# A change to a kernel

A Trainium2 kernel in raw Bass. Each change is traced through the code before it is run; then its result is given, and at the end why.

## The inputs

From the reference program:

~~~python
kernel_name = 'mk_adj_resnorm_d1_adj_r2_e8f7cf'
~~~

The reference program's inputs, by name, type and shape:

~~~text
x: float32 [32, 256, 384]
adj: float32 [32, 256, 256]
L0_gnn_wq: float32 [384, 384]
L0_gnn_bq: float32 [384]
L0_gnn_wk: float32 [384, 384]
L0_gnn_bk: float32 [384]
L0_gnn_wv: float32 [384, 384]
L0_gnn_bv: float32 [384]
L0_gnn_wo: float32 [384, 384]
L0_gnn_bo: float32 [384]
L0_gnn_w1: float32 [384, 1536]
L0_gnn_b1: float32 [1536]
L0_gnn_w2: float32 [1536, 384]
L0_gnn_b2: float32 [384]
L0_gnn_alpha1: float32 [384]
L0_gnn_gamma1: float32 [384]
L0_gnn_alpha2: float32 [384]
L0_gnn_gamma2: float32 [384]
~~~

## The kernel

This version passes the check below. Parts that the changes do not touch are left out, as marked.

~~~python
from contextlib import ExitStack
import concourse.bass as bass
from concourse import mybir
F32 = mybir.dt.float32
F32R = mybir.dt.float32r
ALU = mybir.AluOpType
ACT = mybir.ActivationFunctionType
P = 128
RMS_EPS = 1e-6
LN_EPS = 1e-5
def resnorm_kernel(nc, x, x_t, adj, wq, bq, wk, bk, wv, bv, wo, bo, w1, b1, w2, b2,
                   alpha1, gamma1, alpha2, gamma2, out):
    B, N, D = x.shape
    F = w1.shape[1]
    H = 8
    DH = D // H
    NPAIR = H // 2
    PW = 64 + DH
    KT = D // P
    FT = F // P
    BPB = 2
    TB = BPB * N
    NT = TB // P
    QT = N // P
    NBLK = B // BPB
    STEPS = H * BPB
    LAST = STEPS + 3
    SCALE = float(DH) ** -0.5
    QK0, VP, QKP = 2, NT, 2 * (NPAIR - 1)
    PROJ = QK0 + VP + QKP
# ... lines 31 to 34 left out
    with ExitStack() as ctx:
        cursor = [nc.sbuf_base + (-nc.sbuf_base) % 64]
        def put(name, shape, dt=F32, at=None):
            size = 4
            for n in shape[1:]:
                size *= n
            if at is None:
                at = cursor[0]
                cursor[0] += size + (-size) % 32
            return nc.alloc_sbuf_tensor_at(name, shape, dt, offset=at)
        def sem(name):
            return ctx.enter_context(nc.semaphore(name))
        wq_h, wq_l, wk_h, wk_l = [put(n, [P, KT, NPAIR * PW], F32R) for n in ("wq_h", "wq_l", "wk_h", "wk_l")]
        wv_h, wv_l = put("wv_h", [P, KT, D], F32R), put("wv_l", [P, KT, D], F32R)
        wo_h, wo_l = put("wo_h", [P, NPAIR, D], F32R), put("wo_l", [P, NPAIR, D], F32R)
# ... lines 50 to 53 left out
        ident = put("ident", [P, P])
# ... lines 55 to 62 left out
        nadj = put("nadj", [P, NT, N])
        xt_raw = put("xt_raw", [P, KT, TB])
        xt_h, xt_l = put("xt_h", [P, KT, TB], F32R), put("xt_l", [P, KT, TB], F32R)
        xb = put("xb", [P, NT, D])
        xg = put("xg", [P, 2, D])
        x1 = put("x1", [P, NT, D])
        junk = put("junk", [P, D])
        qh0, ql0, kh0, kl0 = [put(n, [P, TB], F32R) for n in ("qh0", "ql0", "kh0", "kl0")]
        over_ctx = cursor[0]
        ctx_h, ctx_l = put("ctx_h", [P, NPAIR, TB], F32R), put("ctx_l", [P, NPAIR, TB], F32R)
        g_h = put("g_h", [P, 4, TB], F32R, at=over_ctx)
        g_l = put("g_l", [P, 4, TB], F32R, at=over_ctx + 4 * TB * 4)
        over_att = cursor[0]
        qh1, ql1, kh1, kl1 = [put(n, [P, TB], F32R) for n in ("qh1", "ql1", "kh1", "kl1")]
        prob = put("prob", [P, 3, QT * N])
        pt_h, pt_l = put("pt_h", [P, 2, TB], F32R), put("pt_l", [P, 2, TB], F32R)
        row = TB * 4
        x1t_h = put("x1t_h", [P, KT, TB], F32R, at=over_att)
        x1t_l = put("x1t_l", [P, KT, TB], F32R, at=over_att + KT * row)
        tnh = put("tnh", [P, 2, TB], at=over_att + 2 * KT * row)
        sil = put("sil", [P, 2, TB], at=over_att + (2 * KT + 2) * row)
        STAGE = 1536
        stage = [put(f"stage{n}", [P, STAGE], at=over_ctx + n * STAGE * 4) for n in range(6)]
        qh, ql, kh, kl = (qh0, qh1), (ql0, ql1), (kh0, kh1), (kl0, kl1)
        psum = ctx.enter_context(nc.psum_tensor("psum", [P, 8, 512], F32))
        PROJ_BANK, SCORE_BANK, PT_BANK, CTX_BANK = (0, 1), (2, 3), (4, 5), (6, 7)
        WO_BANK = (2, 3, 4, 5)
        X1T_BANK = (6, 7, 2)
        F1_BANK = (2, 3)
        F2_BANK = (4, 5, 6, 7)
        NCHUNK = 10
        w_in = [sem(f"w_in{n}") for n in range(NCHUNK)]
# ... lines 95 to 102 left out
        const_done = sem("const_done")
        ident_done = sem("ident_done")
        scaled = sem("scaled")
        wh_done = sem("wh_done")
        wl_done = sem("wl_done")
        proj_done = sem("proj_done")
        sc_done = sem("sc_done")
        pt_done = sem("pt_done")
        av_done = sem("av_done")
        wo_done = sem("wo_done")
        x1t_done = sem("x1t_done")
# ... lines 114 to 120 left out
        sq1_done = sem("sq1_done")
# ... lines 122 to 127 left out
        max_done = sem("max_done")
        rec_done = sem("rec_done")
        pt_lo = sem("pt_lo")
        ctx_lo = sem("ctx_lo")
        t1_done = sem("t1_done")
        x1_done = sem("x1_done")
        x1t_lo = sem("x1t_lo")
# ... lines 135 to 141 left out
        xt_done = sem("xt_done")
# ... lines 143 to 154 left out
        def since(eng, semaphore, count):
            if not (isinstance(count, int) and count <= 0):
                eng.wait_ge(semaphore, count)
        chunks = [("wq", 0), ("wk", 0), ("wv", 0), ("wo", 0)] + [("w1", k) for k in range(KT)] \
            + [("w2", k) for k in range(FT // 4)]
        assert len(chunks) == NCHUNK
        def stage_of(c):
            return stage[c % len(stage)]
        def chunk_parts(c):
            name, k = chunks[c]
            s = stage_of(c)
            if name in ("wq", "wk"):
                h, l = (wq_h, wq_l) if name == "wq" else (wk_h, wk_l)
                parts = []
                for kk in range(KT):
                    for a in range(2):
                        src = s[:, kk * D:(kk + 1) * D].rearrange("p (r a d) -> p r a d", r=NPAIR, a=2)[:, :, a, :]
                        dst = [w[:, kk, :].rearrange("p (r c) -> p r c", r=NPAIR)[:, :, 64 * a:64 * a + DH]
                               for w in (h, l)]
                        parts.append((src, *dst))
                return parts
            if name == "wv":
                return [(s[:, 0:KT * D].rearrange("p (k n) -> p k n", k=KT), wv_h[:, :, :], wv_l[:, :, :])]
            if name == "wo":
                v = s[:, 0:NPAIR * D].rearrange("p (r n) -> p r n", r=NPAIR)
                return [(v[64 * a:64 * a + DH], wo_h[64 * a:64 * a + DH, :, :], wo_l[64 * a:64 * a + DH, :, :])
                        for a in range(2)]
            if name == "w1":
                return [(s[:, 0:F], w1_h[:, k, :], w1_l[:, k, :])]
            v = s[:, 0:4 * D].rearrange("p (g n) -> p g n", g=4)
            return [(v, w2_h[:, 4 * k:4 * k + 4, :], w2_l[:, 4 * k:4 * k + 4, :])]
        pair_biases = [(bq, nbq), (bk, bkc), (bv, bvc)]
        NCONST = 2 * len(pair_biases) + 2 + 6
        block = ctx.enter_context(nc.Block())
        @block.sync
        def _(sp):
            def load_chunk(c):
                name, k = chunks[c]
                s = stage_of(c)
                if c >= len(stage):
                    sp.wait_ge(wl_done, c - len(stage) + 1)
                if name in ("wq", "wk", "wv"):
                    w = {"wq": wq, "wk": wk, "wv": wv}[name]
                    sp.dma_start(s[:, 0:KT * D].rearrange("p (k n) -> p k n", k=KT),
                                 w.rearrange("(k p) n -> p k n", p=P)).then_inc(w_in[c], 16)
                elif name == "wo":
                    v = s[:, 0:NPAIR * D].rearrange("p (r n) -> p r n", r=NPAIR)
                    src = wo.rearrange("(r a d) n -> a d r n", r=NPAIR, a=2)
                    for a in range(2):
                        sp.dma_start(v[64 * a:64 * a + DH], src[a]).then_inc(w_in[c], 16)
                elif name == "w1":
                    sp.dma_start(s[:, 0:F], w1[k * P:(k + 1) * P, :]).then_inc(w_in[c], 16)
                else:
                    sp.dma_start(s[:, 0:4 * D].rearrange("p (g n) -> p g n", g=4),
                                 w2[4 * k * P:4 * (k + 1) * P, :].rearrange("(g p) n -> p g n", p=P)
                                 ).then_inc(w_in[c], 16)
            def load_xt(i, k):
                sp.dma_start(xt_raw[:, k, :], x_t[k * P:(k + 1) * P, bass.ds(i * TB, TB)]).then_inc(xt_in[k], 16)
            def load_adj(i):
                sp.dma_start(nadj[:, :, :], adj_v[:, bass.ds(i * NT, NT), :]).then_inc(adj_in, 16)
            def load_x(dst, i, t, arrived):
                sp.dma_start(dst, xf[bass.ds(i * TB + t * P, P), :]).then_inc(arrived, 16)
            def loads_and_stores(i, tail, more):
                if tail:
                    j = i - 1
                    for t in range(NT):
                        if t < 2:
                            sp.wait_ge(w_done, j * NT + t + 1)
                            load_x(xg[:, t, :], j, t + 2, xg_in[t])
                    for t in range(NT):
                        sp.wait_ge(out_done, j * NT + t + 1)
                        sp.dma_start(outf[bass.ds(j * TB + t * P, P), :], x1[:, t, :]).then_inc(out_dma[t], 16)
                for t in range(NT):
                    since(sp, t1_done, i * NT - NT + t + 1)
                    load_x(xb[:, t, :], i, t, xb_in[t])
                if more:
                    for k in range(KT):
                        sp.wait_ge(xt_done, i * KT + k + 1)
                        load_xt(i + 1, k)
                    sp.wait_ge(max_done, i * (STEPS * QT) + STEPS * QT)
                    load_adj(i + 1)
                for t in range(2):
                    since(sp, w_done, i * NT - NT + t + 3)
                    load_x(xg[:, t, :], i, t, xg_in[t])
            load_chunk(0)
            load_chunk(1)
            for k in range(KT):
                load_xt(0, k)
            load_chunk(2)
            sp.wait_ge(zero_done, 1)
            for dram, tile in pair_biases:
                src = dram.rearrange("(r a d) -> a d r", r=NPAIR, a=2)
# ... lines 247 to 250 left out
            for tile, dram in ((bo_bc, bo), (gb2_bc, gamma1), (a1_bc, alpha1), (a2_bc, alpha2),
                               (g2_bc, gamma2), (junk, b2)):
                sp.dma_start(tile[:, :], dram.partition_broadcast(P)).then_inc(const_in, 16)
            load_adj(0)
            for c in range(3, NCHUNK):
                load_chunk(c)
            loads_and_stores(0, tail=False, more=True)
            with sp.Fori(1, NBLK - 1) as i:
# ... lines 259 to 270 left out
        def _(pool):
# ... lines 272 to 283 left out
            def normalise(i, s):
                pool.wait_ge(rec_done, i * STEPS + s + 1)
                pool.sem_inc(pool_past, 1)
                for q in range(QT):
                    c = s * QT + q
                    last = pool.tensor_scalar(prob[:, s % 3, q * N:(q + 1) * N], prob[:, s % 3, q * N:(q + 1) * N],
                                              rrec[:, c:c + 1], 0.0, ALU.mult, ALU.add)
                last.then_inc(prob_done, 1)
            def add_xb(i, t):
                pool.wait_ge(xb_in[t], i * 16 + 16)
                pool.tensor_tensor(xb[:, t, :], xb[:, t, :], bo_bc[:, :], ALU.add).then_inc(xb_done, 1)
# ... lines 295 to 303 left out
            def norm1_root(i, t):
                pool.wait_ge(sq1_done, i * NT + t + 1)
                rsqrt_mean(ss1, ms1, r1, t, RMS_EPS, ms1_done, r1_done, i * NT + t + 1)
# ... lines 307 to 321 left out
            def tail_step(j, s):
                if s == 0:
                    norm2_root(j, 0)
                if s == 1:
                    norm2_root(j, 1)
                    norm2_root(j, 2)
                if s == 2:
                    norm2_root(j, 3)
                if s in (4, 5):
                    add_xg(j, s - 2)
                if s in (3, 4, 6, 7):
                    layer_mean(j, {3: 0, 4: 1, 6: 2, 7: 3}[s])
                if s in (4, 5, 7, 8):
                    layer_root(j, {4: 0, 5: 1, 7: 2, 8: 3}[s])
            def work(i, tail, more):
                for s in range(STEPS):
                    if tail:
                        tail_step(i - 1, s)
                    if 9 <= s < 9 + NT and s < 13:
                        add_xb(i, s - 9)
                    if more and s in (13, 14, 15):
                        split_xt(i + 1, s - 13)
                    normalise(i, s)
                for t in range(NT):
                    norm1_root(i, t)
                for t in range(NT):
                    add_b2(i, t)
                if more:
                    negate_adj(i + 1)
                for t in range(2):
                    add_xg(i, t)
# ... lines 353 to 372 left out
                tail_step(NBLK - 1, s)
        @block.scalar
        def _(act):
            def proj_high(n, bank, dst, bias=None):
                act.wait_ge(proj_done, n + 1)
                src = psum[0:dst.shape[0], bank, 0:dst.shape[1]]
                if bias is None:
                    act.activation(dst, src, ACT.Copy).then_inc(proj_h, 1)
                else:
                    act.activation(dst, src, ACT.Identity, bias=bias).then_inc(proj_h, 1)
            def qk_high(i, p, which):
                n = i * PROJ + (which if p == 0 else QK0 + VP + 2 * (p - 1) + which)
                since(act, sc_done, i * STEPS + 4 * (p - 1))
                proj_high(n, PROJ_BANK[which], (qh, kh)[which][p % 2][0:PW, :], (nbq, bkc)[which][0:PW, p:p + 1])
            def v_high(i, t):
                since(act, av_done, i * STEPS)
                proj_high(i * PROJ + QK0 + t, PROJ_BANK[t % 2], v_h[:, t, :])
            def exponentials(i, s):
                for q in range(QT):
                    c = s * QT + q
                    act.wait_ge(max_done, i * (STEPS * QT) + c + 1)
                    part = prob[:, s % 3, q * N:(q + 1) * N]
                    act.activation(part, part, ACT.Exp, bias=nmax[:, c:c + 1], scale=-1.0,
                                   accum_out=rsum[:, c:c + 1]).then_inc(exp_done, 1)
            def pt_high(i, s):
                act.wait_ge(pt_done, i * STEPS + s + 1)
                since(act, av_done, i * STEPS + s - 1)
                act.activation(pt_h[:, s % 2, :], psum[:, PT_BANK[s % 2], :], ACT.Copy).then_inc(pt_hi, 1)
            def ctx_high(i, hd):
                p, a = hd // 2, hd % 2
                m = 64 if a == 0 else DH
                act.wait_ge(av_done, i * STEPS + 2 * hd + 2)
                act.activation(ctx_h[64 * a:64 * a + m, p, :], psum[0:m, CTX_BANK[hd % 2], :], ACT.Identity,
                               bias=bvc[64 * a:64 * a + m, p:p + 1]).then_inc(ctx_hi, 1)
            def square1(i, t):
                act.wait_ge(t1_done, i * NT + t + 1)
                act.activation(psum[:, WO_BANK[t], 0:D], x1[:, t, :], ACT.Square,
                               accum_out=ss1[:, t:t + 1]).then_inc(sq1_done, 1)
            def x1t_high(i, k):
                act.wait_ge(x1t_done, i * KT + k + 1)
                act.activation(x1t_h[:, k, :], psum[:, X1T_BANK[k], :], ACT.Identity,
                               bias=g1c[:, k:k + 1]).then_inc(x1t_hi, 1)
            def silu_terms(i, f):
                act.wait_ge(f1_done, i * FT + f + 1)
                if f >= 2:
                    act.wait_ge(g_lo, i * FT + f - 1)
                src = psum[:, F1_BANK[f % 2], :]
                act.activation(tnh[:, f % 2, :], src, ACT.Tanh, bias=hb1[:, f:f + 1], scale=0.5)
                act.activation(sil[:, f % 2, :], src, ACT.Identity, bias=hb1[:, f:f + 1], scale=0.5)\
                    .then_inc(tz_done, 1)
            def hidden_high(i, f):
                act.wait_ge(g_done, i * FT + f + 1)
                if f >= 4:
                    act.wait_ge(f2_step, i * 8 + f - 3)
                act.activation(g_h[:, f % 4, :], sil[:, f % 2, :], ACT.Copy).then_inc(g_hi, 1)
# ... lines 428 to 436 left out
            def tail_step(j, s):
                if s == 0:
                    for t in range(NT):
                        square2(j, t)
                if s in (4, 5, 7, 8):
                    variance(j, {4: 0, 5: 1, 7: 2, 8: 3}[s])
            def work(i, tail, more):
                for s in range(LAST + 1):
                    if tail:
                        tail_step(i - 1, s)
                    p = s // 4 + 1
                    if p < NPAIR and s % 4 in (2, 3):
                        qk_high(i, p, s % 4 - 2)
                    if more and s in (17, 18):
                        qk_high(i + 1, 0, s - 17)
                    if s % 2 == 1 and 5 <= s <= LAST:
                        ctx_high(i, (s - 5) // 2)
                    if 2 <= s < STEPS + 2:
                        pt_high(i, s - 2)
                    if s < STEPS:
                        exponentials(i, s)
                for t in range(NT):
                    square1(i, t)
                if more:
                    for t in range(NT - 1):
                        v_high(i + 1, t)
                for k in range(KT):
                    x1t_high(i, k)
                if more:
                    v_high(i + 1, NT - 1)
                for f in range(FT):
                    silu_terms(i, f)
                    hidden_high(i, f)
            act.wait_ge(zero_done, 1)
            for c in range(NCHUNK):
                act.wait_ge(w_in[c], 32 if chunks[c][0] == "wo" else 16)
                if c == 0:
                    act.wait_ge(scaled, 1)
                for staged, high, _ in chunk_parts(c):
                    last = act.activation(high, staged, ACT.Copy)
                last.then_inc(wh_done, 1)
                if c == 2:
                    act.wait_ge(const_done, 1)
                    for which in range(2):
                        qk_high(0, 0, which)
                    for t in range(NT):
                        v_high(0, t)
            work(0, tail=False, more=True)
            with act.Fori(1, NBLK - 1) as i:
                work(i, tail=True, more=True)
# ... lines 487 to 490 left out
        def _(dve):
            def low(dst, src, bias, high, done):
                if bias is None:
                    dve.tensor_tensor(dst, src, high.bitcast(F32), ALU.subtract).then_inc(done, 1)
                else:
                    dve.scalar_tensor_tensor(out=dst, in0=src, scalar=bias, in1=high.bitcast(F32),
                                             op0=ALU.add, op1=ALU.subtract).then_inc(done, 1)
            def qk_low(i, p, which):
                n = i * PROJ + (which if p == 0 else QK0 + VP + 2 * (p - 1) + which)
                dve.wait_ge(proj_h, n + 1)
                low((ql, kl)[which][p % 2][0:PW, :], psum[0:PW, PROJ_BANK[which], :],
                    (nbq, bkc)[which][0:PW, p:p + 1], (qh, kh)[which][p % 2][0:PW, :], proj_l)
            def v_low(i, t):
                dve.wait_ge(proj_h, i * PROJ + QK0 + t + 1)
                low(v_l[:, t, :], psum[:, PROJ_BANK[t % 2], 0:D], None, v_h[:, t, :], proj_l)
            def maxima(i, s):
                dve.wait_ge(sc_done, i * STEPS + s + 1)
                since(dve, pt_done, i * STEPS + s - 2)
                if s == 0:
                    dve.wait_ge(nadj_done, i + 1)
                dve.sem_inc(dve_past, 1)
                b = s % BPB
                for q in range(QT):
                    c = s * QT + q
                    dve.tensor_tensor_reduce(prob[:, s % 3, q * N:(q + 1) * N],
                                             psum[:, SCORE_BANK[s % 2], q * N:(q + 1) * N],
                                             nadj[:, b * QT + q, :], 1.0, 3.0e38, ALU.add, ALU.min,
                                             nmax[:, c:c + 1]).then_inc(max_done, 1)
            def reciprocals(i, s):
                dve.wait_ge(exp_done, i * (STEPS * QT) + (s + 1) * QT)
                dve.reciprocal(rrec[:, s * QT:(s + 1) * QT], rsum[:, s * QT:(s + 1) * QT]).then_inc(rec_done, 1)
            def pt_low(i, s):
                dve.wait_ge(pt_hi, i * STEPS + s + 1)
                low(pt_l[:, s % 2, :], psum[:, PT_BANK[s % 2], :], None, pt_h[:, s % 2, :], pt_lo)
            def ctx_low(i, hd):
                p, a = hd // 2, hd % 2
                m = 64 if a == 0 else DH
                dve.wait_ge(ctx_hi, i * H + hd + 1)
                low(ctx_l[64 * a:64 * a + m, p, :], psum[0:m, CTX_BANK[hd % 2], :],
                    bvc[64 * a:64 * a + m, p:p + 1], ctx_h[64 * a:64 * a + m, p, :], ctx_lo)
            def residual1(i, t):
                dve.wait_ge(wo_done, i * NT + t + 1)
                dve.wait_ge(xb_done, i * NT + t + 1)
                since(dve, out_dma[t], i * 16)
                dve.tensor_tensor(x1[:, t, :], psum[:, WO_BANK[t], 0:D], xb[:, t, :], ALU.add).then_inc(t1_done, 1)
            def norm1(i, t):
                dve.wait_ge(r1_done, i * NT + t + 1)
                dve.scalar_tensor_tensor(out=x1[:, t, :], in0=x1[:, t, :], scalar=r1[:, t:t + 1], in1=a1_bc[:, :],
                                         op0=ALU.mult, op1=ALU.mult).then_inc(x1_done, 1)
            def x1t_low(i, k):
                dve.wait_ge(x1t_hi, i * KT + k + 1)
                low(x1t_l[:, k, :], psum[:, X1T_BANK[k], :], g1c[:, k:k + 1], x1t_h[:, k, :], x1t_lo)
            def hidden(i, f):
                dve.wait_ge(tz_done, i * FT + f + 1)
                dve.scalar_tensor_tensor(out=sil[:, f % 2, :], in0=tnh[:, f % 2, :], scalar=1.0, in1=sil[:, f % 2, :],
                                         op0=ALU.add, op1=ALU.mult).then_inc(g_done, 1)
                dve.wait_ge(g_hi, i * FT + f + 1)
                low(g_l[:, f % 4, :], sil[:, f % 2, :], None, g_h[:, f % 4, :], g_lo)
# ... lines 549 to 562 left out
            def tail_step(j, s):
                if s == 0:
                    for t in range(NT):
                        residual2(j, t)
                if s in (2, 3, 5, 6):
                    residual3(j, {2: 0, 3: 1, 5: 2, 6: 3}[s])
                if s in (5, 6, 8, 9):
                    layer_norm(j, {5: 0, 6: 1, 8: 2, 9: 3}[s])
            def work(i, tail, more):
                for s in range(LAST + 1):
                    if tail and s == 0:
                        tail_step(i - 1, s)
                    if s < STEPS:
                        maxima(i, s)
                    p = s // 4 + 1
                    if p < NPAIR and s % 4 in (2, 3):
                        qk_low(i, p, s % 4 - 2)
                    if more and s in (17, 18):
                        qk_low(i + 1, 0, s - 17)
                    if s % 2 == 1 and 5 <= s <= LAST:
                        ctx_low(i, (s - 5) // 2)
                    if 1 <= s <= STEPS:
                        reciprocals(i, s - 1)
                    if 2 <= s < STEPS + 2:
                        pt_low(i, s - 2)
                    if tail and s > 0:
                        tail_step(i - 1, s)
                for t in range(NT):
                    residual1(i, t)
                if more:
                    v_low(i + 1, 0)
                norm1(i, 0)
                norm1(i, 1)
                if more:
                    v_low(i + 1, 1)
                norm1(i, 2)
                norm1(i, 3)
                if more:
                    v_low(i + 1, 2)
                for k in range(KT):
                    x1t_low(i, k)
                if more:
                    v_low(i + 1, NT - 1)
                for f in range(FT):
                    hidden(i, f)
            for w in (nbq, bkc, bvc):
                last = dve.memset(w[:, :], 0.0)
            for w in (wq_h, wq_l, wk_h, wk_l, wo_h, wo_l):
                last = dve.memset(w[:, :, :].bitcast(F32), 0.0)
            last.then_inc(zero_done, 1)
            for c in range(NCHUNK):
                dve.wait_ge(wh_done, c + 1)
                for staged, high, lo in chunk_parts(c):
                    last = dve.tensor_tensor(lo, staged, high.bitcast(F32), ALU.subtract)
                last.then_inc(wl_done, 1)
                if c == 2:
                    for which in range(2):
                        qk_low(0, 0, which)
                    for t in range(NT):
                        v_low(0, t)
            work(0, tail=False, more=True)
            with dve.Fori(1, NBLK - 1) as i:
                work(i, tail=True, more=True)
# ... lines 626 to 629 left out
        def _(pe):
            def three(o, ah, al, bh, bl, start=True, stop=True):
                pe.matmul(o, ah, bh, start=start, stop=False)
                pe.matmul(o, ah, bl, start=False, stop=False)
                return pe.matmul(o, al, bh, start=False, stop=stop)
            def qk_part(i, p, which, k):
                n = i * PROJ + (which if p == 0 else QK0 + VP + 2 * (p - 1) + which)
                if k == 0:
                    since(pe, proj_l, n - 1)
                if p == 0:
                    pe.wait_ge(xt_done, i * KT + k + 1)
                wh, wl = ((wq_h, wq_l), (wk_h, wk_l))[which]
                cols = slice(p * PW, (p + 1) * PW)
                last = three(psum[0:PW, PROJ_BANK[which], :], wh[:, k, cols], wl[:, k, cols],
                             xt_h[:, k, :], xt_l[:, k, :], start=(k == 0), stop=(k == KT - 1))
                if k == KT - 1:
                    last.then_inc(proj_done, 1)
            def v_tile(i, t):
                n = i * PROJ + QK0 + t
                since(pe, proj_l, n - 1)
                tok = slice(t * P, (t + 1) * P)
                for k in range(KT):
                    last = three(psum[:, PROJ_BANK[t % 2], 0:D], xt_h[:, k, tok], xt_l[:, k, tok],
                                 wv_h[:, k, :], wv_l[:, k, :], start=(k == 0), stop=(k == KT - 1))
                last.then_inc(proj_done, 1)
# ... lines 655 to 669 left out
            def transposes(i, s):
                pe.wait_ge(prob_done, i * STEPS + s + 1)
                if s >= 2:
                    pe.wait_ge(pt_lo, i * STEPS + s - 1)
                else:
                    since(pe, sq2_done, i * NT - NT + s + 1)
                for kt in range(QT):
                    for q in range(QT):
                        last = pe.transpose(psum[:, PT_BANK[s % 2], kt * N + q * P:kt * N + (q + 1) * P],
                                            prob[:, s % 3, q * N + kt * P:q * N + (kt + 1) * P], ident[:, :])
                last.then_inc(pt_done, 1)
            def context(i, s):
                hd, b = s // 2, s % 2
                m = 64 if hd % 2 == 0 else DH
                if s == 0:
                    pe.wait_ge(proj_l, i * PROJ + QK0 + VP)
                if b == 0:
                    if hd >= 2:
                        pe.wait_ge(ctx_lo, i * H + hd - 1)
                    else:
                        since(pe, sq2_done, i * NT - NT + 3 + hd)
                pe.wait_ge(pt_lo, i * STEPS + s + 1)
                cols = slice(hd * DH, hd * DH + m)
                for kt in range(QT):
                    ps = slice(kt * N, (kt + 1) * N)
                    last = three(psum[0:m, CTX_BANK[hd % 2], b * N:(b + 1) * N],
                                 v_h[:, b * QT + kt, cols], v_l[:, b * QT + kt, cols],
                                 pt_h[:, s % 2, ps], pt_l[:, s % 2, ps], start=(kt == 0), stop=(kt == QT - 1))
                last.then_inc(av_done, 1)
            def out_proj(i, t, pairs):
                if pairs[0] == 0:
                    if t < 2:
                        pe.wait_ge(max_done, i * (STEPS * QT) + (STEPS - 1 + t) * QT)
                    else:
                        pe.wait_ge(pt_lo, i * STEPS + STEPS - 3 + t)
                if t == 0:
                    pe.wait_ge(ctx_lo, i * H + 2 * (pairs[-1] + 1))
                tok = slice(t * P, (t + 1) * P)
                for p in pairs:
                    last = three(psum[:, WO_BANK[t], 0:D], ctx_h[0:PW, p, tok], ctx_l[0:PW, p, tok],
                                 wo_h[0:PW, p, :], wo_l[0:PW, p, :], start=(p == 0), stop=(p == NPAIR - 1))
                if pairs[-1] == NPAIR - 1:
                    last.then_inc(wo_done, 1)
            def x1_transposes(i):
                pe.wait_ge(x1_done, i * NT + NT)
                pe.wait_ge(ctx_lo, i * H + H)
                pe.wait_ge(sq1_done, i * NT + NT)
                for k in range(KT):
                    for t in range(NT):
                        last = pe.transpose(psum[:, X1T_BANK[k], t * P:(t + 1) * P],
                                            x1[:, t, k * P:(k + 1) * P], ident[:, :])
                    last.then_inc(x1t_done, 1)
            def ff1(i, f):
                if f == 0:
                    pe.wait_ge(x1t_lo, i * KT + KT)
                if f >= 2:
                    pe.wait_ge(tz_done, i * FT + f - 1)
                fs = slice(f * P, (f + 1) * P)
                for k in range(KT):
                    last = three(psum[:, F1_BANK[f % 2], :], w1_h[:, k, fs], w1_l[:, k, fs],
                                 x1t_h[:, k, :], x1t_l[:, k, :], start=(k == 0), stop=(k == KT - 1))
                last.then_inc(f1_done, 1)
            def ff2(i, f):
                pe.wait_ge(g_lo, i * FT + f + 1)
                for t in range(NT):
                    tok = slice(t * P, (t + 1) * P)
                    last = three(psum[:, F2_BANK[t], 0:D], g_h[:, f % 4, tok], g_l[:, f % 4, tok],
                                 w2_h[:, f, :], w2_l[:, f, :], start=(f == 0), stop=(f == FT - 1))
                    if f == FT - 1:
                        last.then_inc(f2_done, 1)
                if f < 8:
                    last.then_inc(f2_step, 1)
            def work(i, more):
                for s in range(STEPS + 3):
                    if s < STEPS:
                        scores(i, s)
                    if 2 <= s < STEPS + 2:
                        transposes(i, s - 2)
                    p = s // 4 + 1
                    if p < NPAIR and s % 4 < 3:
                        for n in (2 * (s % 4), 2 * (s % 4) + 1):
                            qk_part(i, p, n // KT, n % KT)
                    if more and s in (STEPS, STEPS + 1):
                        for k in range(KT):
                            qk_part(i + 1, 0, s - STEPS, k)
                    if s >= 3:
                        context(i, s - 3)
                for t in range(NT):
                    out_proj(i, t, (0, 1, 2))
                for t in range(NT):
                    out_proj(i, t, (3,))
                if more:
                    for t in range(NT - 1):
                        v_tile(i + 1, t)
                x1_transposes(i)
                if more:
                    v_tile(i + 1, NT - 1)
                for f in range(FT + 2):
                    if f < FT:
                        ff1(i, f)
                    if f >= 2:
                        ff2(i, f - 2)
            pe.wait_ge(ident_done, 2)
            pe.wait_ge(wl_done, 2)
            for which in range(2):
                for k in range(KT):
                    qk_part(0, 0, which, k)
            pe.wait_ge(wl_done, 3)
            for t in range(NT):
                v_tile(0, t)
            pe.wait_ge(wl_done, NCHUNK)
            work(0, more=True)
            with pe.Fori(1, NBLK - 1) as i:
                work(i, more=True)
            work(NBLK - 1, more=False)
_INS = ["x", "x_t", "adj"] + ["L0_gnn_" + n for n in (
    "wq", "bq", "wk", "bk", "wv", "bv", "wo", "bo", "w1", "b1", "w2", "b2", "alpha1", "gamma1", "alpha2", "gamma2")]
def kernel(**inputs):
# ... lines 788 to 796 left out
    for name in _INS:
        a = _np.ascontiguousarray(data[name])
        arrays[f"in_{name}_dram"] = a
        args.append(nc.dram_tensor(f"in_{name}_dram", a.shape, _mybir.dt.from_np(a.dtype), kind="ExternalInput").ap())
    out = nc.dram_tensor("out_0_dram", x.shape, _mybir.dt.from_np(x.dtype), kind="ExternalOutput").ap()
# ... lines 802 to 805 left out
~~~

## The check

Each version is built for the chip and then run in the instruction-level simulator with its race detector on. The run must end, and the outputs must be finite and agree with the reference within bounds. A version can fail by a data race, a semaphore race, a deadlock, NaN or inf, wrong values, a read of memory that it has not written, or a refusal by the build. The simulator fills memory that was never written with NaN and refuses most reads of bytes that still belong to an earlier tile.

## Change 1, to the kernel above

~~~diff
--- before.py
+++ after.py
@@ -24,7 +24,9 @@
     QT = N // P
     NBLK = B // BPB
     STEPS = H * BPB
-    LAST = STEPS + 3
+    T_LAG, C_LAG = 3, 4
+    LAST = STEPS + C_LAG
+    SLOTS = T_LAG + 1
     SCALE = float(DH) ** -0.5
     QK0, VP, QKP = 2, NT, 2 * (NPAIR - 1)
     PROJ = QK0 + VP + QKP
@@ -63,9 +65,11 @@
         nadj = put("nadj", [P, NT, N])
         xt_raw = put("xt_raw", [P, KT, TB])
         xt_h, xt_l = put("xt_h", [P, KT, TB], F32R), put("xt_l", [P, KT, TB], F32R)
+        over_xb = cursor[0]
         xb = put("xb", [P, NT, D])
+        over_x1 = cursor[0]
+        x1 = put("x1", [P, NT, D])
         xg = put("xg", [P, 2, D])
-        x1 = put("x1", [P, NT, D])
         junk = put("junk", [P, D])
         qh0, ql0, kh0, kl0 = [put(n, [P, TB], F32R) for n in ("qh0", "ql0", "kh0", "kl0")]
         over_ctx = cursor[0]
@@ -74,21 +78,23 @@
         g_l = put("g_l", [P, 4, TB], F32R, at=over_ctx + 4 * TB * 4)
         over_att = cursor[0]
         qh1, ql1, kh1, kl1 = [put(n, [P, TB], F32R) for n in ("qh1", "ql1", "kh1", "kl1")]
-        prob = put("prob", [P, 3, QT * N])
+        prob = put("prob", [P, SLOTS, QT * N])
         pt_h, pt_l = put("pt_h", [P, 2, TB], F32R), put("pt_l", [P, 2, TB], F32R)
         row = TB * 4
         x1t_h = put("x1t_h", [P, KT, TB], F32R, at=over_att)
         x1t_l = put("x1t_l", [P, KT, TB], F32R, at=over_att + KT * row)
         tnh = put("tnh", [P, 2, TB], at=over_att + 2 * KT * row)
         sil = put("sil", [P, 2, TB], at=over_att + (2 * KT + 2) * row)
-        STAGE = 1536
-        stage = [put(f"stage{n}", [P, STAGE], at=over_ctx + n * STAGE * 4) for n in range(6)]
+        STAGE = NT * D
+        EARLY = 3
+        stage = [put(f"stage{n}", [P, STAGE], at=over_ctx + n * STAGE * 4) for n in range(EARLY)]
+        stage += [put("stage_x1", [P, STAGE], at=over_x1), put("stage_xb", [P, STAGE], at=over_xb)]
         qh, ql, kh, kl = (qh0, qh1), (ql0, ql1), (kh0, kh1), (kl0, kl1)
         psum = ctx.enter_context(nc.psum_tensor("psum", [P, 8, 512], F32))
         PROJ_BANK, SCORE_BANK, PT_BANK, CTX_BANK = (0, 1), (2, 3), (4, 5), (6, 7)
         WO_BANK = (2, 3, 4, 5)
         X1T_BANK = (6, 7, 2)
-        F1_BANK = (2, 3)
+        F1_BANK = (3, 2)
         F2_BANK = (4, 5, 6, 7)
         NCHUNK = 10
         w_in = [sem(f"w_in{n}") for n in range(NCHUNK)]
@@ -159,7 +165,10 @@
             + [("w2", k) for k in range(FT // 4)]
         assert len(chunks) == NCHUNK
         def stage_of(c):
-            return stage[c % len(stage)]
+            return stage[c if c < EARLY else EARLY + (c - EARLY) % 2]
+        def chunk_at(s):
+            c = EARLY + s // 2
+            return c if s % 2 == 1 and c < NCHUNK else None
         def chunk_parts(c):
             name, k = chunks[c]
             s = stage_of(c)
@@ -191,8 +200,8 @@
             def load_chunk(c):
                 name, k = chunks[c]
                 s = stage_of(c)
-                if c >= len(stage):
-                    sp.wait_ge(wl_done, c - len(stage) + 1)
+                if c >= EARLY + 2:
+                    sp.wait_ge(wl_done, c - 1)
                 if name in ("wq", "wk", "wv"):
                     w = {"wq": wq, "wk": wk, "wv": wv}[name]
                     sp.dma_start(s[:, 0:KT * D].rearrange("p (k n) -> p k n", k=KT),
@@ -224,6 +233,8 @@
                     for t in range(NT):
                         sp.wait_ge(out_done, j * NT + t + 1)
                         sp.dma_start(outf[bass.ds(j * TB + t * P, P), :], x1[:, t, :]).then_inc(out_dma[t], 16)
+                if not tail:
+                    sp.wait_ge(wl_done, NCHUNK)
                 for t in range(NT):
                     since(sp, t1_done, i * NT - NT + t + 1)
                     load_x(xb[:, t, :], i, t, xb_in[t])
@@ -237,9 +248,9 @@
                     since(sp, w_done, i * NT - NT + t + 3)
                     load_x(xg[:, t, :], i, t, xg_in[t])
             load_chunk(0)
-            load_chunk(1)
             for k in range(KT):
                 load_xt(0, k)
+            load_chunk(1)
             load_chunk(2)
             sp.wait_ge(zero_done, 1)
             for dram, tile in pair_biases:
@@ -252,7 +263,7 @@
                                (g2_bc, gamma2), (junk, b2)):
                 sp.dma_start(tile[:, :], dram.partition_broadcast(P)).then_inc(const_in, 16)
             load_adj(0)
-            for c in range(3, NCHUNK):
+            for c in range(EARLY, NCHUNK):
                 load_chunk(c)
             loads_and_stores(0, tail=False, more=True)
             with sp.Fori(1, NBLK - 1) as i:
@@ -286,7 +297,7 @@
                 pool.sem_inc(pool_past, 1)
                 for q in range(QT):
                     c = s * QT + q
-                    last = pool.tensor_scalar(prob[:, s % 3, q * N:(q + 1) * N], prob[:, s % 3, q * N:(q + 1) * N],
+                    last = pool.tensor_scalar(prob[:, s % SLOTS, q * N:(q + 1) * N], prob[:, s % SLOTS, q * N:(q + 1) * N],
                                               rrec[:, c:c + 1], 0.0, ALU.mult, ALU.add)
                 last.then_inc(prob_done, 1)
             def add_xb(i, t):
@@ -373,6 +384,13 @@
                 tail_step(NBLK - 1, s)
         @block.scalar
         def _(act):
+            def weights_high(c):
+                act.wait_ge(w_in[c], 32 if chunks[c][0] == "wo" else 16)
+                if c == 0:
+                    act.wait_ge(scaled, 1)
+                for staged, high, _ in chunk_parts(c):
+                    last = act.activation(high, staged, ACT.Copy)
+                last.then_inc(wh_done, 1)
             def proj_high(n, bank, dst, bias=None):
                 act.wait_ge(proj_done, n + 1)
                 src = psum[0:dst.shape[0], bank, 0:dst.shape[1]]
@@ -391,7 +409,7 @@
                 for q in range(QT):
                     c = s * QT + q
                     act.wait_ge(max_done, i * (STEPS * QT) + c + 1)
-                    part = prob[:, s % 3, q * N:(q + 1) * N]
+                    part = prob[:, s % SLOTS, q * N:(q + 1) * N]
                     act.activation(part, part, ACT.Exp, bias=nmax[:, c:c + 1], scale=-1.0,
                                    accum_out=rsum[:, c:c + 1]).then_inc(exp_done, 1)
             def pt_high(i, s):
@@ -449,38 +467,35 @@
                         qk_high(i, p, s % 4 - 2)
                     if more and s in (17, 18):
                         qk_high(i + 1, 0, s - 17)
-                    if s % 2 == 1 and 5 <= s <= LAST:
-                        ctx_high(i, (s - 5) // 2)
-                    if 2 <= s < STEPS + 2:
-                        pt_high(i, s - 2)
+                    if s >= C_LAG + 2 and (s - C_LAG) % 2 == 0:
+                        ctx_high(i, (s - C_LAG - 2) // 2)
+                    if T_LAG <= s < STEPS + T_LAG:
+                        pt_high(i, s - T_LAG)
                     if s < STEPS:
                         exponentials(i, s)
+                    if not tail and chunk_at(s) is not None:
+                        weights_high(chunk_at(s))
+                if more:
+                    for t in range(2):
+                        v_high(i + 1, t)
                 for t in range(NT):
                     square1(i, t)
-                if more:
-                    for t in range(NT - 1):
-                        v_high(i + 1, t)
                 for k in range(KT):
                     x1t_high(i, k)
                 if more:
-                    v_high(i + 1, NT - 1)
+                    for t in range(2, NT):
+                        v_high(i + 1, t)
                 for f in range(FT):
                     silu_terms(i, f)
                     hidden_high(i, f)
             act.wait_ge(zero_done, 1)
-            for c in range(NCHUNK):
-                act.wait_ge(w_in[c], 32 if chunks[c][0] == "wo" else 16)
-                if c == 0:
-                    act.wait_ge(scaled, 1)
-                for staged, high, _ in chunk_parts(c):
-                    last = act.activation(high, staged, ACT.Copy)
-                last.then_inc(wh_done, 1)
-                if c == 2:
-                    act.wait_ge(const_done, 1)
-                    for which in range(2):
-                        qk_high(0, 0, which)
-                    for t in range(NT):
-                        v_high(0, t)
+            for c in range(EARLY):
+                weights_high(c)
+            act.wait_ge(const_done, 1)
+            for which in range(2):
+                qk_high(0, 0, which)
+            for t in range(NT):
+                v_high(0, t)
             work(0, tail=False, more=True)
             with act.Fori(1, NBLK - 1) as i:
                 work(i, tail=True, more=True)
@@ -495,6 +510,11 @@
                 else:
                     dve.scalar_tensor_tensor(out=dst, in0=src, scalar=bias, in1=high.bitcast(F32),
                                              op0=ALU.add, op1=ALU.subtract).then_inc(done, 1)
+            def weights_low(c):
+                dve.wait_ge(wh_done, c + 1)
+                for staged, high, lo in chunk_parts(c):
+                    last = dve.tensor_tensor(lo, staged, high.bitcast(F32), ALU.subtract)
+                last.then_inc(wl_done, 1)
             def qk_low(i, p, which):
                 n = i * PROJ + (which if p == 0 else QK0 + VP + 2 * (p - 1) + which)
                 dve.wait_ge(proj_h, n + 1)
@@ -505,14 +525,14 @@
                 low(v_l[:, t, :], psum[:, PROJ_BANK[t % 2], 0:D], None, v_h[:, t, :], proj_l)
             def maxima(i, s):
                 dve.wait_ge(sc_done, i * STEPS + s + 1)
-                since(dve, pt_done, i * STEPS + s - 2)
+                since(dve, pt_done, i * STEPS + s - SLOTS + 1)
                 if s == 0:
                     dve.wait_ge(nadj_done, i + 1)
                 dve.sem_inc(dve_past, 1)
                 b = s % BPB
                 for q in range(QT):
                     c = s * QT + q
-                    dve.tensor_tensor_reduce(prob[:, s % 3, q * N:(q + 1) * N],
+                    dve.tensor_tensor_reduce(prob[:, s % SLOTS, q * N:(q + 1) * N],
                                              psum[:, SCORE_BANK[s % 2], q * N:(q + 1) * N],
                                              nadj[:, b * QT + q, :], 1.0, 3.0e38, ALU.add, ALU.min,
                                              nmax[:, c:c + 1]).then_inc(max_done, 1)
@@ -579,47 +599,45 @@
                         qk_low(i, p, s % 4 - 2)
                     if more and s in (17, 18):
                         qk_low(i + 1, 0, s - 17)
-                    if s % 2 == 1 and 5 <= s <= LAST:
-                        ctx_low(i, (s - 5) // 2)
+                    if s >= C_LAG + 2 and (s - C_LAG) % 2 == 0:
+                        ctx_low(i, (s - C_LAG - 2) // 2)
                     if 1 <= s <= STEPS:
                         reciprocals(i, s - 1)
-                    if 2 <= s < STEPS + 2:
-                        pt_low(i, s - 2)
+                    if T_LAG <= s < STEPS + T_LAG:
+                        pt_low(i, s - T_LAG)
                     if tail and s > 0:
                         tail_step(i - 1, s)
+                    if not tail and chunk_at(s) is not None:
+                        weights_low(chunk_at(s))
+                if more:
+                    for t in range(2):
+                        v_low(i + 1, t)
                 for t in range(NT):
                     residual1(i, t)
-                if more:
-                    v_low(i + 1, 0)
-                norm1(i, 0)
-                norm1(i, 1)
-                if more:
-                    v_low(i + 1, 1)
-                norm1(i, 2)
-                norm1(i, 3)
-                if more:
-                    v_low(i + 1, 2)
+                    if t > 0:
+                        norm1(i, t - 1)
+                norm1(i, NT - 1)
                 for k in range(KT):
                     x1t_low(i, k)
                 if more:
-                    v_low(i + 1, NT - 1)
+                    for t in range(2, NT):
+                        v_low(i + 1, t)
                 for f in range(FT):
                     hidden(i, f)
             for w in (nbq, bkc, bvc):
                 last = dve.memset(w[:, :], 0.0)
-            for w in (wq_h, wq_l, wk_h, wk_l, wo_h, wo_l):
-                last = dve.memset(w[:, :, :].bitcast(F32), 0.0)
+            for w in (wq_h, wq_l, wk_h, wk_l):
+                gaps = w[:, :, :].rearrange("p k (r c) -> p (k r) c", r=NPAIR)[:, :, DH:64]
+                last = dve.memset(gaps.bitcast(F32), 0.0)
+            for w in (wo_h, wo_l):
+                last = dve.memset(w[32:64, :, :].bitcast(F32), 0.0)
             last.then_inc(zero_done, 1)
-            for c in range(NCHUNK):
-                dve.wait_ge(wh_done, c + 1)
-                for staged, high, lo in chunk_parts(c):
-                    last = dve.tensor_tensor(lo, staged, high.bitcast(F32), ALU.subtract)
-                last.then_inc(wl_done, 1)
-                if c == 2:
-                    for which in range(2):
-                        qk_low(0, 0, which)
-                    for t in range(NT):
-                        v_low(0, t)
+            for c in range(EARLY):
+                weights_low(c)
+            for which in range(2):
+                qk_low(0, 0, which)
+            for t in range(NT):
+                v_low(0, t)
             work(0, tail=False, more=True)
             with dve.Fori(1, NBLK - 1) as i:
                 work(i, tail=True, more=True)
@@ -676,7 +694,7 @@
                 for kt in range(QT):
                     for q in range(QT):
                         last = pe.transpose(psum[:, PT_BANK[s % 2], kt * N + q * P:kt * N + (q + 1) * P],
-                                            prob[:, s % 3, q * N + kt * P:q * N + (kt + 1) * P], ident[:, :])
+                                            prob[:, s % SLOTS, q * N + kt * P:q * N + (kt + 1) * P], ident[:, :])
                 last.then_inc(pt_done, 1)
             def context(i, s):
                 hd, b = s // 2, s % 2
@@ -696,41 +714,45 @@
                                  v_h[:, b * QT + kt, cols], v_l[:, b * QT + kt, cols],
                                  pt_h[:, s % 2, ps], pt_l[:, s % 2, ps], start=(kt == 0), stop=(kt == QT - 1))
                 last.then_inc(av_done, 1)
-            def out_proj(i, t, pairs):
-                if pairs[0] == 0:
-                    if t < 2:
-                        pe.wait_ge(max_done, i * (STEPS * QT) + (STEPS - 1 + t) * QT)
-                    else:
-                        pe.wait_ge(pt_lo, i * STEPS + STEPS - 3 + t)
-                if t == 0:
-                    pe.wait_ge(ctx_lo, i * H + 2 * (pairs[-1] + 1))
+            def out_proj(i, t):
+                if t < 2:
+                    pe.wait_ge(max_done, i * (STEPS * QT) + (STEPS - 1 + t) * QT)
+                else:
+                    pe.wait_ge(pt_lo, i * STEPS + STEPS - 3 + t)
                 tok = slice(t * P, (t + 1) * P)
-                for p in pairs:
+                for p in range(NPAIR):
+                    if t == 0:
+                        pe.wait_ge(ctx_lo, i * H + 2 * (p + 1))
+                        pe.wait_ge(wl_done, EARLY + 1)
                     last = three(psum[:, WO_BANK[t], 0:D], ctx_h[0:PW, p, tok], ctx_l[0:PW, p, tok],
                                  wo_h[0:PW, p, :], wo_l[0:PW, p, :], start=(p == 0), stop=(p == NPAIR - 1))
-                if pairs[-1] == NPAIR - 1:
-                    last.then_inc(wo_done, 1)
-            def x1_transposes(i):
-                pe.wait_ge(x1_done, i * NT + NT)
-                pe.wait_ge(ctx_lo, i * H + H)
-                pe.wait_ge(sq1_done, i * NT + NT)
+                last.then_inc(wo_done, 1)
+            def x1_transposes(i, t):
+                pe.wait_ge(x1_done, i * NT + t + 1)
+                if t == 0:
+                    pe.wait_ge(sq1_done, i * NT + 1)
                 for k in range(KT):
-                    for t in range(NT):
-                        last = pe.transpose(psum[:, X1T_BANK[k], t * P:(t + 1) * P],
-                                            x1[:, t, k * P:(k + 1) * P], ident[:, :])
-                    last.then_inc(x1t_done, 1)
+                    last = pe.transpose(psum[:, X1T_BANK[k], t * P:(t + 1) * P],
+                                        x1[:, t, k * P:(k + 1) * P], ident[:, :])
+                    if t == NT - 1:
+                        last.then_inc(x1t_done, 1)
             def ff1(i, f):
                 if f == 0:
-                    pe.wait_ge(x1t_lo, i * KT + KT)
+                    pe.wait_ge(sq1_done, i * NT + 2)
                 if f >= 2:
                     pe.wait_ge(tz_done, i * FT + f - 1)
                 fs = slice(f * P, (f + 1) * P)
                 for k in range(KT):
+                    if f == 0:
+                        pe.wait_ge(x1t_lo, i * KT + k + 1)
+                        pe.wait_ge(wl_done, EARLY + 2 + k)
                     last = three(psum[:, F1_BANK[f % 2], :], w1_h[:, k, fs], w1_l[:, k, fs],
                                  x1t_h[:, k, :], x1t_l[:, k, :], start=(k == 0), stop=(k == KT - 1))
                 last.then_inc(f1_done, 1)
             def ff2(i, f):
                 pe.wait_ge(g_lo, i * FT + f + 1)
+                if f % 4 == 0:
+                    pe.wait_ge(wl_done, EARLY + 1 + KT + f // 4 + 1)
                 for t in range(NT):
                     tok = slice(t * P, (t + 1) * P)
                     last = three(psum[:, F2_BANK[t], 0:D], g_h[:, f % 4, tok], g_l[:, f % 4, tok],
@@ -740,11 +762,11 @@
                 if f < 8:
                     last.then_inc(f2_step, 1)
             def work(i, more):
-                for s in range(STEPS + 3):
+                for s in range(STEPS + C_LAG):
                     if s < STEPS:
                         scores(i, s)
-                    if 2 <= s < STEPS + 2:
-                        transposes(i, s - 2)
+                    if T_LAG <= s < STEPS + T_LAG:
+                        transposes(i, s - T_LAG)
                     p = s // 4 + 1
                     if p < NPAIR and s % 4 < 3:
                         for n in (2 * (s % 4), 2 * (s % 4) + 1):
@@ -752,18 +774,19 @@
                     if more and s in (STEPS, STEPS + 1):
                         for k in range(KT):
                             qk_part(i + 1, 0, s - STEPS, k)
-                    if s >= 3:
-                        context(i, s - 3)
+                    if s >= C_LAG:
+                        context(i, s - C_LAG)
+                    if more and s in (STEPS + 2, STEPS + 3):
+                        v_tile(i + 1, s - STEPS - 2)
                 for t in range(NT):
-                    out_proj(i, t, (0, 1, 2))
-                for t in range(NT):
-                    out_proj(i, t, (3,))
+                    out_proj(i, t)
+                x1_transposes(i, 0)
                 if more:
-                    for t in range(NT - 1):
-                        v_tile(i + 1, t)
-                x1_transposes(i)
+                    v_tile(i + 1, 2)
+                for t in range(1, NT):
+                    x1_transposes(i, t)
                 if more:
-                    v_tile(i + 1, NT - 1)
+                    v_tile(i + 1, 3)
                 for f in range(FT + 2):
                     if f < FT:
                         ff1(i, f)
@@ -777,7 +800,6 @@
             pe.wait_ge(wl_done, 3)
             for t in range(NT):
                 v_tile(0, t)
-            pe.wait_ge(wl_done, NCHUNK)
             work(0, more=True)
             with pe.Fori(1, NBLK - 1) as i:
                 work(i, more=True)
~~~

### Trace

1. Hunks in order.
- Constants: `T_LAG, C_LAG = 3, 4`, `LAST = STEPS + C_LAG`, `SLOTS = 4`.
- Layout: `x1` moves before `xg`; `over_xb` and `over_x1` are recorded; `prob` gets 4 slots.
- Stages: three at `over_ctx`, one over `x1`, one over `xb`. `F1_BANK` becomes (3, 2).
- `stage_of` changes and `chunk_at` is new. The `load_chunk` wait on `wl_done` changes.
- SP: `sp.wait_ge(wl_done, NCHUNK)` before the first `xb` loads; `load_chunk(1)` follows the `xt` loads.
- Pool: only the `prob` slot index in `normalise`.
- ACT and DVE: `weights_high`/`weights_low`; chunks 3 to 9 move into block 0's steps; context, transpose, `v` and norm work are rescheduled; the memsets are narrowed.
- PE: `out_proj`, `x1_transposes`, `ff1`, `ff2` and `work` are reordered, with new `wl_done` waits; the `wl_done` NCHUNK wait goes.

2. Sizes. `n // KT` over six parts and three `X1T_BANK` entries give KT = 3, D = 384. H = 8 gives DH = 48, NPAIR = 4, PW = 112. The tail maps use t = 0..3, so NT = 4, TB = 512, N = 256, QT = 2. STEPS = 16. NCHUNK = 10 with `4 + KT + FT // 4` gives FT = 12, F = 1536. The assert still holds.

3. Layout. A stage is 4·384·4 = 6144 bytes, exactly the size of `x1` and of `xb`. Three stages take 18432 bytes from `over_ctx`; ctx takes 16384, so stage 2 covers the first 2048 bytes of `qh1`. Could `qh1` be written while stage 2 is read? `qk_high(0, 1, 0)` waits `proj_done` 7, and PE reaches that projection only after `pe.wait_ge(wl_done, 3)`. That wait closes it. The att overlay needs 12288 + 4096 + 4096 = 20480 bytes inside 8192 + 8192 + 8192 = 24576. Growth is 2048 bytes, and the total cannot be formed from the printed lines.

4. Memsets. The weight copies fill columns 0:48 and 64:112 of each pair, and `[:, :, DH:64]` fills 48:64. The k stride of 448 is 4·112, so `(k r)` merges. `wo` copies fill partitions 0:48 and 64:112; the memset fills 32:64, whose rows 32:48 are overwritten after `act.wait_ge(zero_done, 1)`. The bytes that `0:PW` reads are all covered. The start partition of 32 is a quadrant start, and DVE may write SBUF.

5. Stage reuse. Chunks 3, 5, 7, 9 use `x1`; chunks 4, 6, 8 use `xb`. Chunk 5 waits `wl_done` 4, so chunk 3 is consumed; chunk 9 waits `wl_done` 8, so chunk 7 is consumed. DVE's low pass for a chunk follows `wh_done`, so ACT's read is ordered too. No overwrite occurs here.

6. When chunks are consumed in block 0. `chunk_at(s)` for odd s is 3 + s // 2: s = 1 gives 3, s = 7 gives 6, s = 9 gives 7, s = 11 gives 8, s = 13 gives 9, s = 15 gives 10, which is refused by `c < NCHUNK`. So `weights_low(9)`, which raises `wl_done` to 10, is at the end of DVE step 13.

7. Who waits for `wl_done` 10? In `loads_and_stores(0, tail=False, ...)` SP runs `sp.wait_ge(wl_done, NCHUNK)` and only then `load_x(xb[:, t, :], i, t, xb_in[t])`. The printed call sites give no other increment of `xb_in`. The consumer is Pool: `pool.wait_ge(xb_in[t], i * 16 + 16)` in `add_xb`. Pool's `work` issues `add_xb(i, s - 9)` for s = 9..12, before `normalise(i, s)` of the same step. The diff leaves that placement alone. Question: can DVE reach the end of step 13 while Pool stands in front of `normalise(0, 9)`?

8. State with Pool at step 9. `normalise(0, 0)` to `normalise(0, 8)` are done, so `prob_done` = 9. `add_xb(0, 0)` waits `xb_in[0]` ≥ 16, now 0. PE reaches step 12, where `transposes(0, 9)` runs `pe.wait_ge(prob_done, i * STEPS + s + 1)`, that is 10. PE stops and `pt_done` stays at 9.

9. ACT at step 12 runs `pt_high(0, 12 - 3)`, which waits `pt_done` ≥ 10, so ACT never reaches `weights_high(9)` at step 13. DVE at step 12 runs `pt_low(0, 9)`, which waits `pt_hi` ≥ 10, and stops. Even without that, `maxima(0, 13)` waits `pt_done` ≥ 13 - 4 + 1 = 10. `wl_done` stands at 9: chunks 3 to 8 were consumed by step 11, so nothing supplies the tenth increment.

10. The cycle: Pool waits for `xb_in[0]`; SP waits for `wl_done` 10; DVE waits for `pt_hi` 10; ACT waits for `pt_done` 10; PE waits for `prob_done` 10, which Pool issues after its wait. Every edge is a counted semaphore wait followed by program order on one queue, so no timing breaks it. The earlier kernel had no `wl_done` wait in front of the `xb` loads and consumed all chunks before `work(0)`, which is why Pool's step 9 was reachable there.

11. Left-out lines: Pool's call for block 0, `scores`, `split_xt` and others are not printed. `add_xb` is unconditional inside Pool's printed `work`, so the `tail` and `more` flags cannot avoid it.

12. Remaining places up to the stall. `ctx_high(0, hd)` at step 6 + 2hd waits `av_done` 2hd + 2, given by PE at step 2hd + 5. `context` at PE step 2hd + 4 waits `ctx_lo` hd - 1, given by DVE at step 2hd + 2. `prob` slot s % 4 is rewritten after `pt_done` s - 3, which is `transposes(s - 4)`. `pt_h` reuse waits `av_done` s - 1, the reader of two steps before. The early `v_tile(i + 1, ...)`, the swapped `F1_BANK` and the per-tile transposes all come after PE step 12 of block 0 and are never reached.

13. Weighing: no race or unwritten read was found before the stall, and no operand looks refused. The stall in steps 8 to 10 holds on every schedule in the first block. The expected result is a hang, with five queues waiting on each other.

Verdict before the run: it deadlocks (chance of passing: 3 in 100).

### Result

The version deadlocked.

~~~text
DeadlockException: Deadlock detected!
simulate(): machine quiescent with 7 timeline(s) still parked — deadlock:
  Core 0: ACT waits for PE, PE waits for PL, PL waits for SP, SP waits for DVE, DVE waits for ACT.
  The program has branches, so an instruction said to be still to come may never run.
  Core 0: ACT is stuck at I-1154 (EventSemaphore, just before kernel.py:418): pt_done (Sem135) is 9 and must be >= 10. PE I-3495 (Matmult, kernel.py:696) would add 1, but comes 4 instructions after I-3491, where PE is stuck; 38 more instructions would add to it.
  Core 0: PE is stuck at I-3491 (EventSemaphore, just before kernel.py:696): prob_done (Sem165) is 9 and must be >= 10. PL I-426 (TensorScalarPtr, kernel.py:300) would add 1, but comes 3 instructions after I-422, where PL is stuck; 38 more instructions would add to it.
  Core 0: PL is stuck at I-422 (TensorTensor, kernel.py:305): xb_in0 (Sem115) is 0 and must be >= 16. SP I-160 (DMACopy, kernel.py:225) would add 16, but SP is stuck at it; 2 more instructions would add to it.
  Core 0: SP is stuck at I-160 (DMACopy, kernel.py:225): wl_done (Sem132) is 9 and must be >= 10. DVE I-2255 (TensorTensor, kernel.py:516) would add 1, but comes 8 instructions after I-2244, where DVE is stuck.
  Core 0: DVE is stuck at I-2244 (TensorTensor, kernel.py:509): pt_hi (Sem143) is 9 and must be >= 10. ACT I-1155 (Activation, kernel.py:418) would add 1, but comes 1 instruction after I-1154, where ACT is stuck; 38 more instructions would add to it.
~~~

## Trying a fix

Steps 7 to 10 found it: SP's wl_done 9 of 10 holds back xb_in0, while prob_done, pt_done and pt_hi stop at 9. Chunk 8, the last staged over `xb`, is consumed at count 9; chunk 9 lies in `x1`. The wait needs `NCHUNK - 1`.

~~~diff
--- before.py
+++ after.py
@@ -235,5 +235,5 @@
                         sp.dma_start(outf[bass.ds(j * TB + t * P, P), :], x1[:, t, :]).then_inc(out_dma[t], 16)
                 if not tail:
-                    sp.wait_ge(wl_done, NCHUNK)
+                    sp.wait_ge(wl_done, NCHUNK - 1)
                 for t in range(NT):
                     since(sp, t1_done, i * NT - NT + t + 1)
~~~

DVE raises wl_done to 9 at the end of step 11, which needs only normalise(0, 8), so the xb loads can start. Chunk 9 stays safe: DVE reads it at step 13, residual1 writes `x1` only after `wo_done`, which PE raises behind its wait for `ctx_lo` 8, a later DVE increment, and wh_done orders ACT's read. The risk is in what the stall hid: early `v_tile`, swapped `F1_BANK`, per-tile transposes, and left-out waits. The printed waits recount cleanly, so a pass is likely. Chance of passing: 86 in 100.

The patched version passed the check.

The run confirms that count 9 frees the `xb` loads and that block 0 and the later blocks then complete with agreeing outputs; the patched version was not run on a chip. The patch cures the fault and gives up no part of the change. The forecast's "needs only normalise(0, 8)" is too narrow: `weights_low(8)` also follows `wh_done`, for which ACT waits on `w_in[8]`.

## Why change 1 failed

The rule comes from the code: in-order queues and counted waits that form a cycle hang on every schedule. Before change 1, ACT and DVE consumed all chunks ahead of `work(0)`, and no stage lay over `xb`, so its loads needed no such wait. A chip would hang too; the Trainium skill's page "Debugging Trainium Hangs" lists unsatisfiable semaphore waits as a cause. The failing version was not run on a chip.

The trace in hindsight. The forecast before the run of change 1 was right, by the real cause. Steps 6 to 10 decided it, and what they say of change 1 holds. The last sentence of step 10 is false about the earlier kernel as worded: there `load_chunk(6)` to `load_chunk(9)` waited for `wl_done` 1 to 4 ahead of the `xb` loads on SP's queue. ACT and DVE supplied those counts before `work(0)`, so those waits closed no cycle. Step 11 rested on Pool's unprinted call for block 0; the message settles it by placing PL at the `xb_in0` wait. The unprinted space total of step 3 is settled for the build, since the program was simulated. The places that step 12 calls unreached were not exercised by the failing run; the patched version keeps those lines, reached them and passed.

To carry over. When one-time setup work is spread into the steps of a pipeline and a load is made to wait for a piece of it, find the last piece that the load's bytes really depend on and the step that raises its increment. Then check that the increment does not depend, through any chain of engines, on work that is queued behind a wait for that load.
